# A change to a kernel

A Trainium2 kernel in raw Bass. Each change is traced through the code before it is run; then its result is given, and at the end why.

## The inputs

From the reference program:

~~~python
kernel_name = 'mk_xattn_ffn_d1_seqx_r4_b780c4'
~~~

The reference program's inputs, by name, type and shape:

~~~text
x: float32 [1, 2048, 256]
ctx_1024: float32 [1, 1601, 256]
L0_xattn_Wq: float32 [256, 256]
L0_xattn_bq: float32 [256]
L0_xattn_Wk: float32 [256, 256]
L0_xattn_bk: float32 [256]
L0_xattn_Wv: float32 [256, 256]
L0_xattn_bv: float32 [256]
L0_xattn_Wo: float32 [256, 256]
L0_xattn_bo: float32 [256]
L0_ffn_w1: float32 [1024, 256]
L0_ffn_b1: float32 [1024]
L0_ffn_w2: float32 [256, 1024]
L0_ffn_b2: float32 [256]
~~~

## The kernel

This version passes the check below. Parts that the changes do not touch are left out, as marked.

~~~python
from contextlib import ExitStack
import numpy as np
import concourse.bass as bass
from concourse import mybir
F32 = mybir.dt.float32
BF16 = mybir.dt.bfloat16
ALU = mybir.AluOpType
ACT = mybir.ActivationFunctionType
AX = mybir.AxisListType
P = 128
D = 256
DC = D // P
T = 2048
S = 1601
F = 1024
FB = F // P
BANK = 512
TOPK = 32
ROUNDS = TOPK // 8
TILES = T // P
PAIRS = TILES // 2
SB = -(-S // P)
S_LAST = S - (SB - 1) * P
SC = -(-S // BANK)
CHUNKS = [(c * BANK, min(BANK, S - c * BANK)) for c in range(SC)]
QUADS = [(g, min(g + 4, SB)) for g in range(0, SB, 4)]
NT = len(QUADS)
DV = D + 1
SCALE = float(D) ** -0.5
EPS = 1e-5
LOWEST = -3.4028234e38
MAGIC = 12582912.0
STEPS = 2 * ROUNDS
TURNS = 2 * NT + 1 + 1 + 4
RESULTS = 1 + 1 + 1 + 4 + 1
LOOP = (2, PAIRS - 1)
LAST_ROUND = PAIRS + 2
class Count:
    def __init__(self, per_round):
        self.per_round, self.before, self.loop = per_round, 0, None
    def next(self):
        n = self.before
        self.before += 1
        return n if self.loop is None else (self.loop - LOOP[0]) * self.per_round + n
    def enter(self, register):
        self.loop, self.entry = register, self.before
    def leave(self):
        assert self.before == self.entry + self.per_round
        self.loop = None
        self.before = self.entry + self.per_round * (LOOP[1] - LOOP[0])
def rounds(engine, do_round, counts=()):
    for r in range(LOOP[0]):
        do_round(r, r)
    with engine.Fori(LOOP[0], LOOP[1]) as r:
        for c in counts:
            c.enter(r)
        do_round(r, LOOP[0])
        for c in counts:
            c.leave()
    for r in range(LOOP[1], LAST_ROUND):
        do_round(r, r)
def build(nc, x, ctx, Wq, bq, Wk, bk, Wv, bv, Wo, bo, w1, b1, w2, b2, out):
    x_rows = x.rearrange("a t d -> (a t) d")
    out_rows = out.rearrange("a t d -> (a t) d")
    ctx_rows = ctx.rearrange("a s d -> (a s) d")
    with ExitStack() as stack:
        def sb(name, shape, dt=F32):
            return stack.enter_context(nc.sbuf_tensor(name, shape, dt))
        def sem(name):
            return stack.enter_context(nc.semaphore(name))
        score = [stack.enter_context(nc.psum_tensor(f"score{c}", [P, BANK], F32)) for c in range(SC)]
        turn = [stack.enter_context(nc.psum_tensor(f"turn{c}", [P, BANK], F32)) for c in range(2)]
        result = [stack.enter_context(nc.psum_tensor(f"result{c}", [P, BANK], F32)) for c in range(2)]
        prep = turn + result
        W4 = {n: sb(f"w_{n}", [P, DC, D]) for n in "qkvo"}
        WT = {n: sb(f"wt_{n}", [P, DC, D]) for n in "qkvo"}
# ... lines 77 to 79 left out
        w2T = sb("w2T", [P, FB, D], BF16)
        bq_col, bk_col, bv_col = (sb(n, [P, DC]) for n in ("bq_col", "bk_col", "bv_col"))
# ... lines 82 to 98 left out
        x_in = sb("x_in", [P, 2, D])
# ... lines 100 to 104 left out
        qT = sb("qT", [P, DC, 2 * P])
# ... lines 106 to 117 left out
        cen = sb("cen", [P, 2, D])
        cen_max = sb("cen_max", [P, 2])
# ... lines 120 to 126 left out
        row2 = sb("row2", [P, 8, 2])
        y2 = sb("y2", [P, 2, F])
        y2T = sb("y2T", [P, FB, 2 * P], BF16)
        x2b = sb("x2b", [P, 2, D])
        o_sb = sb("o_sb", [P, 2, D])
        wqk_in, wvo_in, ctx_in, wff_in, bias_in = (sem(n) for n in ("wqk_in", "wvo_in", "ctx_in", "wff_in", "bias_in"))
        x_in_done, x_res_in, stored = sem("x_in_done"), sem("x_res_in"), sem("stored")
        const_ready, ident_ready = sem("const_ready"), sem("ident_ready")
        prep_ready, prep_taken = sem("prep_ready"), sem("prep_taken")
        wsum_ready, ternary_ready, wscale_step = sem("wsum_ready"), sem("ternary_ready"), sem("wscale_step")
        ln1_step, ln1_row, xn_ready, q_ready = sem("ln1_step"), sem("ln1_row"), sem("xn_ready"), sem("q_ready")
        s_ready, s_copied, topk_step, max_ready = sem("s_ready"), sem("s_copied"), sem("topk_step"), sem("max_ready")
        e_ready, e_left_ready, p_ready = sem("e_ready"), sem("e_left_ready"), sem("p_ready")
        turned, turn_taken = sem("turned"), sem("turn_taken")
        result_ready, result_taken = sem("result_ready"), sem("result_taken")
        x2_step, xb_ready = sem("x2_step"), sem("xb_ready")
        row1_step, y1_ready, x2b_ready = sem("row1_step"), sem("y1_ready"), sem("x2b_ready")
        h_ready, g_ready, g_sq_ready, g_max_ready = sem("h_ready"), sem("g_ready"), sem("g_sq_ready"), sem("g_max_ready")
        row2_step, y2_ready, o_ready = sem("row2_step"), sem("y2_ready"), sem("o_ready")
        JOB_WQK = 0
        JOB_CTX = JOB_WQK + 2
        NCTX = -(-SB // 2)
        JOB_K = JOB_CTX + NCTX
        JOB_Q0 = JOB_K + SC * DC
        JOB_WVO = JOB_Q0 + 2
        JOB_V = JOB_WVO + 2
        JOB_VO = JOB_V + SC * DC
        JOB_MEAN = JOB_VO + NCTX
        JOB_W1 = JOB_MEAN + 1
        JOB_W2 = JOB_W1 + 4
        PREPS = JOB_W2 + 4
        ROW1, ROW2, X2S = 13, 8, 7
        waits_passed = {"pool": sem("pool_waits_passed"), "dve": sem("dve_waits_passed")}
        def wait_apart(engine, semaphore, value):
            engine.wait_ge(semaphore, value)
            if not isinstance(value, int):
                engine.sem_inc(waits_passed["pool" if engine.engine == nc.gpsimd.engine else "dve"], 1)
        block = stack.enter_context(nc.Block())
        @block.sync
        def _(sp):
            def w_load(n, W, s):
                sp.dma_start(W4[n][:, :, :], W.rearrange("(c p) d -> p c d", p=P)).then_inc(s, 16)
            w_load("k", Wk, wqk_in)
            w_load("q", Wq, wqk_in)
            full = SB - 1
            half = full // 2
            sp.dma_start(ctx_sb[:, 0:half, :],
                         ctx_rows[0:half * P, :].rearrange("(b p) d -> p b d", p=P)).then_inc(ctx_in, 16)
            for u in range(2):
                sp.dma_start(x_in[:, u, :], x_rows[u * P:(u + 1) * P, :]).then_inc(x_in_done, 16)
            sp.dma_start(ctx_sb[:, half:full, :],
                         ctx_rows[half * P:full * P, :].rearrange("(b p) d -> p b d", p=P)).then_inc(ctx_in, 16)
            sp.dma_start(ctx_sb[0:S_LAST, full, :], ctx_rows[full * P:S, :]).then_inc(ctx_in, 16)
            w_load("v", Wv, wvo_in)
            w_load("o", Wo, wvo_in)
            sp.dma_start(w1_sb[:, :, :], w1.rearrange("(b p) d -> p b d", p=P)).then_inc(wff_in, 16)
            sp.dma_start(w2_sb[:, :, :], w2.rearrange("(c p) f -> p c f", p=P)).then_inc(wff_in, 16)
            for u in range(2):
                sp.dma_start(x_res[:, u, :], x_rows[u * P:(u + 1) * P, :]).then_inc(x_res_in, 16)
            def do_round(r, stage):
                if stage + 1 < PAIRS:
                    for u in range(2):
                        sp.wait_ge(xn_ready, r * 2 + u + 1)
                        sp.dma_start(x_in[:, u, :], x_rows[bass.ds((r * 2 + 2 + u) * P, P), :]).then_inc(x_in_done, 16)
                if 1 <= stage < PAIRS:
                    for u in range(2):
                        sp.wait_ge(x2_step, (r * 2 - 2 + u) * X2S + 2)
                        sp.dma_start(x_res[:, u, :], x_rows[bass.ds((r * 2 + u) * P, P), :]).then_inc(x_res_in, 16)
                if stage >= 2:
                    for u in range(2):
                        sp.wait_ge(o_ready, (r - 2) * 2 + u + 1)
                        sp.dma_start(out_rows[bass.ds(((r - 2) * 2 + u) * P, P), :], o_sb[:, u, :]).then_inc(stored, 16)
            rounds(sp, do_round)
            sp.wait_ge(stored, 16 * TILES)
        @block.gpsimd
        def _(pool):
            pool.memset(ident[:, :], 0.0).then_inc(ident_ready, 1)
            pool.wait_ge(ident_ready, 1)
            pool.affine_select(out=ident[:, :], in_=ident[:, :], compare_op=ALU.not_equal, fill=1.0,
                               base=0, pattern=[[-1, P]], channel_multiplier=1).then_inc(ident_ready, 1)
            pool.memset(minus_half[:, :], -0.5).then_inc(const_ready, 1)
            pool.memset(minus_one[:, :], -1.0).then_inc(const_ready, 1)
# ... lines 209 to 211 left out
            pool.memset(vo[:, :, D:DV], 1.0).then_inc(const_ready, 1)
            pool.dma_start(bk_col[:, :], bk.rearrange("(c p) -> p c", p=P), allow_slow_non_contiguous=True).then_inc(bias_in, 16)
            pool.dma_start(bq_col[:, :], bq.rearrange("(c p) -> p c", p=P), allow_slow_non_contiguous=True).then_inc(bias_in, 16)
            pool.dma_start(bv_col[:, :], bv.rearrange("(c p) -> p c", p=P), allow_slow_non_contiguous=True).then_inc(bias_in, 16)
            pool.dma_start(bo_bc[:, :], bo.partition_broadcast(P)).then_inc(bias_in, 16)
            pool.dma_start(b1_bc[:, :], b1.partition_broadcast(P)).then_inc(bias_in, 16)
            pool.dma_start(b2_bc[:, :], b2.partition_broadcast(P)).then_inc(bias_in, 16)
            pool.wait_ge(const_ready, 6)
            def normalise(j):
                wait_apart(pool, ln1_step, (j + 1) * 4)
                pool.tensor_scalar(ln1_r[:, 0, :], ln1_mv[:, :, 1], EPS, None, ALU.add).then_inc(ln1_row, 1)
                pool.wait_ge(ln1_row, j * 2 + 1)
                pool.tensor_tensor(ln1_r[:, 1, :], ln1_r[:, 0, :], minus_half[:, :], ALU.pow).then_inc(ln1_row, 1)
                wait_apart(pool, ln1_row, j * 2 + 2)
                for u in range(2):
                    pool.tensor_scalar(xn[:, u, :], x_in[:, u, :], ln1_mv[:, u, 0:1], ln1_r[:, 1, u:u + 1],
                                       ALU.subtract, ALU.mult).then_inc(xn_ready, 1)
            def softmax_weights(t, u):
                pool.wait_ge(e_ready, t + 1)
                pool.wait_ge(e_left_ready, t + 1)
                pool.tensor_tensor(e_all[:, u, :], e_all[:, u, :], e_left[:, :], ALU.subtract).then_inc(p_ready, 1)
            def residual(j):
                for u in range(2):
                    if u == 0:
                        pool.wait_ge(x_res_in, (j + 1) * 32)
                        pool.wait_ge(bias_in, 6 * 16)
                    pool.tensor_tensor(x_res[:, u, :], x_res[:, u, :], bo_bc[:, :], ALU.add).then_inc(xb_ready, 1)
            def row_scales_1(j):
                mean_var, base = ln2_mv, j * ROW1
                wait_apart(pool, x2_step, (j + 1) * 2 * X2S)
                n = [0]
                def step(ins):
                    ins.then_inc(row1_step, 1)
                    n[0] += 1
                    wait_apart(pool, row1_step, base + n[0])
                ve, r1, r1s, vn, vne, r2, rr, z, zc, iz, sc, dq = (row1[:, k, :] for k in range(12))
                var = mean_var[:, :, 1]
                step(pool.tensor_scalar(ve, var, EPS, None, ALU.add))
                step(pool.tensor_tensor(r1, ve, minus_half[:, :], ALU.pow))
                step(pool.tensor_tensor(r1s, r1, r1, ALU.mult))
                step(pool.tensor_tensor(vn, r1s, var, ALU.mult))
                step(pool.tensor_scalar(vne, vn, EPS, None, ALU.add))
                step(pool.tensor_tensor(r2, vne, minus_half[:, :], ALU.pow))
                step(pool.tensor_tensor(rr, r1, r2, ALU.mult))
                step(pool.tensor_tensor(z, rr, cen_max[:, :], ALU.mult))
                step(pool.tensor_scalar(zc, z, 1e-5, None, ALU.max))
                step(pool.tensor_tensor(iz, zc, minus_one[:, :], ALU.pow))
                step(pool.tensor_scalar(iz, iz, 127.0, None, ALU.mult))
                step(pool.tensor_tensor(sc, iz, rr, ALU.mult))
                step(pool.tensor_scalar(dq, zc, 1.0 / 127.0, wmean[:, 0:1], ALU.mult, ALU.mult))
            def quantise_1(j):
                for u in range(2):
                    pool.tensor_scalar(y1[:, u, :], cen[:, u, :], row1[:, 10, u:u + 1], MAGIC,
                                       ALU.mult, ALU.add).then_inc(y1_ready, 1)
            def keep_residual(j):
                for u in range(2):
                    pool.tensor_tensor(x2b[:, u, :], x2[:, u, :], b2_bc[:, :], ALU.add).then_inc(x2b_ready, 1)
            def row_scales_2(j):
                base = j * ROW2
                pool.wait_ge(g_sq_ready, (j + 1) * 2)
                wait_apart(pool, g_max_ready, (j + 1) * 2)
                n = [0]
                def step(ins):
                    ins.then_inc(row2_step, 1)
                    n[0] += 1
                    wait_apart(pool, row2_step, base + n[0])
                ms, r, z, zc, iz, iz2, sc, dq = (row2[:, k, :] for k in range(8))
                step(pool.tensor_scalar(ms, g_ssq[:, :], 1.0 / F, EPS, ALU.mult, ALU.add))
                step(pool.tensor_tensor(r, ms, minus_half[:, :], ALU.pow))
                step(pool.tensor_tensor(z, r, g_max[:, :], ALU.mult))
                step(pool.tensor_scalar(zc, z, 1e-5, None, ALU.max))
                step(pool.tensor_tensor(iz, zc, minus_one[:, :], ALU.pow))
                step(pool.tensor_scalar(iz2, iz, 127.0, None, ALU.mult))
                step(pool.tensor_tensor(sc, iz2, r, ALU.mult))
                step(pool.tensor_scalar(dq, zc, 1.0 / 127.0, wmean[:, 1:2], ALU.mult, ALU.mult))
            normalise(0)
            residual(0)
            pool.wait_ge(wscale_step, 2)
            def do_round(r, stage):
                if 1 <= stage <= PAIRS:
                    softmax_weights(r * 2 - 1, 1)
                if 2 <= stage:
                    row_scales_2(r - 2)
                if stage + 1 < PAIRS:
                    if stage >= 1:
                        pass
                    pool.wait_ge(q_ready, (r + 1) * DC)
                    normalise(r + 1)
                if 1 <= stage <= PAIRS:
                    row_scales_1(r - 1)
                    quantise_1(r - 1)
                if stage < PAIRS:
                    softmax_weights(r * 2, 0)
                if 1 <= stage <= PAIRS:
                    if stage >= 2:
                        pool.wait_ge(o_ready, (r - 1) * 2)
                    keep_residual(r - 1)
                if 1 <= stage < PAIRS:
                    residual(r)
            rounds(pool, do_round)
        @block.scalar
        def _(act):
            def taken(n, dst, src, **how):
                act.wait_ge(prep_ready, n + 1)
                act.activation(dst, src, ACT.Identity, **how).then_inc(prep_taken, 1)
            def bank(n):
                return prep[n % 4]
            def copy_scores(t, u, c):
                at, n = CHUNKS[c]
                act.wait_ge(s_ready, t * SC + c + 1)
                act.activation(s_sb[:, u, at:at + n], score[c][:, 0:n], ACT.Copy).then_inc(s_copied, 1)
            def buffer_free(t, u):
                act.wait_ge(topk_step, (t - 2) * STEPS + 2)
                act.wait_ge(e_ready, t - 1)
            act.wait_ge(const_ready, 6)
            for k, n in enumerate("kq"):
                taken(JOB_WQK + k, WT[n][:, :, :], bank(JOB_WQK + k)[:, :].rearrange("p (c o) -> p c o", c=DC))
            for k in range(NCTX):
                n = min(2 * P, S - 2 * k * P)
                src = bank(JOB_CTX + k)[:, :].rearrange("p (c s) -> p c s", c=DC)[:, :, 0:n]
                taken(JOB_CTX + k, ctxT[:, :, 2 * k * P:2 * k * P + n], src)
            act.wait_ge(bias_in, 6 * 16)
            for k in range(SC * DC):
                (at, n), o = CHUNKS[k // DC], k % DC
                taken(JOB_K + k, kT[:, o, at:at + n], bank(JOB_K + k)[:, 0:n], bias=bk_col[:, o:o + 1])
            taken(JOB_Q0, xnT[:, :, :], bank(JOB_Q0)[:, :].rearrange("p (c t) -> p c t", c=DC))
            act.wait_ge(prep_ready, JOB_Q0 + 2)
            for o in range(DC):
                act.activation(qT[:, o, :], bank(JOB_Q0 + 1)[:, o * 2 * P:(o + 1) * 2 * P], ACT.Identity,
                               bias=bq_col[:, o:o + 1]).then_inc(q_ready, 1)
            for c in range(SC):
                copy_scores(0, 0, c)
# ... lines 344 to 347 left out
            for k in range(SC * DC):
                (at, n), o = CHUNKS[k // DC], k % DC
                if k == 0:
                    act.wait_ge(prep_ready, JOB_K)
                taken(JOB_V + k, vT[:, o, at:at + n], bank(JOB_V + k)[:, 0:n], bias=bv_col[:, o:o + 1])
            for k in range(NCTX):
# ... lines 354 to 364 left out
            turns = Count(TURNS)
            def take_turn(dst, cols, parts=1, bias=None):
                k = turns.before % 2
                act.wait_ge(turned, turns.next() + 1)
                src = turn[k][0:dst.shape[0], 0:cols]
                if parts > 1:
                    src = src.rearrange("p (b n) -> p b n", b=parts)
                if bias is None:
                    act.activation(dst, src, ACT.Copy).then_inc(turn_taken, 1)
                else:
                    act.activation(dst, src, ACT.Identity, bias=bias).then_inc(turn_taken, 1)
            def take_weights(q):
                lo, hi = QUADS[q]
                rows = P if hi < SB else S_LAST
                take_turn(pT[0:rows, lo * P:hi * P], (hi - lo) * P)
            def exp_left(t, u):
                act.wait_ge(topk_step, (t + 1) * STEPS)
                if u or not isinstance(t, int) or t > 0:
                    act.wait_ge(p_ready, t)
                act.activation(e_left[:, :], s_left[:, u, :], ACT.Exp, bias=neg_max[:, u:u + 1],
                               scale=SCALE).then_inc(e_left_ready, 1)
            def exp_all(t, u, old):
                act.wait_ge(max_ready, t + 1)
                if old:
                    act.wait_ge(turned, old)
                act.activation(e_all[:, u, :], s_sb[:, u, :], ACT.Exp, bias=neg_max[:, u:u + 1],
                               scale=SCALE).then_inc(e_ready, 1)
            def do_round(r, stage):
                if 1 <= stage <= PAIRS:
                    exp_left(r * 2 - 1, 1)
                if 1 <= stage < PAIRS:
                    buffer_free(r * 2 + 1, 1)
                    for c in range(SC):
                        copy_scores(r * 2 + 1, 1, c)
                if stage + 1 < PAIRS:
                    take_turn(xnT[:, :, :], 2 * D, DC)
                if stage < PAIRS:
                    exp_all(r * 2, 0, None)
                if 1 <= stage <= PAIRS:
                    for q in range(NT):
                        take_weights(q)
                if stage >= 2:
                    act.wait_ge(row2_step, (r - 1) * ROW2)
                    for u in range(2):
                        act.activation(y2[:, u, :], g[:, u, :], ACT.Identity, scale=row2[:, 6, u:u + 1],
                                       bias=magic_col[:, 0:1]).then_inc(y2_ready, 1)
                    for u in range(2):
                        for h in range(2):
                            take_turn(y2T[:, h * 4:h * 4 + 4, u * P:(u + 1) * P], BANK, 4, unmagic_col[:, 0:1])
                if stage < PAIRS:
                    exp_left(r * 2, 0)
                if stage + 1 < PAIRS:
                    buffer_free(r * 2 + 2, 0)
                    for c in range(SC):
                        copy_scores(r * 2 + 2, 0, c)
                if 1 <= stage <= PAIRS:
                    take_turn(y1T[:, :, :], 2 * D, DC, unmagic_col[:, 0:1])
                if stage < PAIRS:
                    exp_all(r * 2 + 1, 1, None)
                    for q in range(NT):
                        take_weights(q)
                if 1 <= stage <= PAIRS:
                    for u in range(2):
                        act.wait_ge(h_ready, ((r - 1) * 2 + u + 1) * 2)
                        act.activation(g[:, u, :], g[:, u, :], ACT.Gelu).then_inc(g_ready, 1)
                    for u in range(2):
                        act.wait_ge(g_ready, (r - 1) * 2 + u + 1)
                        if u or stage >= 2:
                            act.wait_ge(g_sq_ready, (r - 1) * 2 + u)
                        act.activation(g_sq[:, :], g[:, u, :], ACT.Square,
                                       accum_out=g_ssq[:, u:u + 1]).then_inc(g_sq_ready, 1)
            rounds(act, do_round, [turns])
        @block.vector
        def _(dve):
            def ln1_stats(j):
                dve.wait_ge(x_in_done, (j + 1) * 32)
                for u in range(2):
                    dve.bn_stats(ln1_part[:, u, :], x_in[:, u, :]).then_inc(ln1_step, 1)
                for u in range(2):
                    wait_apart(dve, ln1_step, j * 4 + u + 1)
                    dve.bn_aggr(ln1_mv[:, u, :], ln1_part[:, u, :]).then_inc(ln1_step, 1)
            def topk_round(t, u, k):
                src = s_left if k else s_sb
                if k == 0:
                    wait_apart(dve, s_copied, (t + 1) * SC)
                else:
                    wait_apart(dve, topk_step, t * STEPS + 2 * k)
                dve.max(best[:, u, k, :], src[:, u, :]).then_inc(topk_step, 1)
                wait_apart(dve, topk_step, t * STEPS + 2 * k + 1)
                dve.match_replace(s_left[:, u, :], best[:, u, k, :], src[:, u, :], LOWEST).then_inc(topk_step, 1)
                if k == 0:
                    dve.tensor_scalar(neg_max[:, u:u + 1], best[:, u, 0, 0:1], -SCALE, None,
                                      ALU.mult).then_inc(max_ready, 1)
            results = Count(RESULTS)
            def take_result():
                k = results.before % 2
                dve.wait_ge(result_ready, results.next() + 1)
                return result[k]
            def queries(j):
                bank = take_result()
                for o in range(DC):
                    dve.tensor_scalar(qT[:, o, :], bank[:, o * 2 * P:(o + 1) * 2 * P], bq_col[:, o:o + 1], None,
                                      ALU.add).then_inc(q_ready, 1)
                dve.wait_ge(q_ready, (j + 1) * DC)
                dve.nop().then_inc(result_taken, 1)
            def attended(t, u):
                base = t * X2S
                bank = take_result()
                dve.wait_ge(xb_ready, t + 1)
                dve.reciprocal(inv_sum[:, u:u + 1], bank[:, D:DV]).then_inc(x2_step, 1)
                dve.wait_ge(x2_step, base + 1)
                dve.scalar_tensor_tensor(x2[:, u, :], bank[:, 0:D], inv_sum[:, u:u + 1], x_res[:, u, :],
                                         ALU.mult, ALU.add).then_inc(x2_step, 1)
                dve.wait_ge(x2_step, base + 2)
                dve.bn_stats(ln2_part[:, u, :], x2[:, u, :]).then_inc(x2_step, 1)
                wait_apart(dve, x2_step, base + 3)
                dve.bn_aggr(ln2_mv[:, u, :], ln2_part[:, u, :]).then_inc(x2_step, 1)
                dve.wait_ge(x2_step, base + 4)
                dve.tensor_scalar(cen[:, u, :], x2[:, u, :], ln2_mv[:, u, 0:1], None,
                                  ALU.subtract).then_inc(x2_step, 1)
                dve.wait_ge(x2_step, base + 5)
                dve.tensor_reduce(cen_max[:, u:u + 1], cen[:, u, :], AX.X, ALU.max, apply_absolute_value=True).then_inc(x2_step, 1)
                dve.wait_ge(x2_step, base + 6)
                dve.nop().then_inc(x2_step, 1)
                dve.nop().then_inc(result_taken, 1)
            def hidden(j):
                dve.wait_ge(row1_step, (j + 1) * ROW1)
                for u in range(2):
                    for h in range(2):
                        bank = take_result()
                        dve.scalar_tensor_tensor(g[:, u, h * BANK:(h + 1) * BANK], bank[:, :], row1[:, 11, u:u + 1],
                                                 b1_bc[:, h * BANK:(h + 1) * BANK], ALU.mult,
                                                 ALU.add).then_inc(h_ready, 1)
                        dve.wait_ge(h_ready, j * 4 + u * 2 + h + 1)
                        dve.nop().then_inc(result_taken, 1)
            def gelu_max(j):
                for u in range(2):
                    dve.wait_ge(g_ready, j * 2 + u + 1)
                    dve.tensor_reduce(g_max[:, u:u + 1], g[:, u, :], AX.X, ALU.max, apply_absolute_value=True).then_inc(g_max_ready, 1)
            def outputs(j):
                bank = take_result()
                dve.wait_ge(x2b_ready, (j + 1) * 2)
                if not isinstance(j, int) or j > 0:
                    dve.wait_ge(stored, j * 32)
                for u in range(2):
                    dve.scalar_tensor_tensor(o_sb[:, u, :], bank[:, u * D:(u + 1) * D], row2[:, 7, u:u + 1],
                                             x2b[:, u, :], ALU.mult, ALU.add).then_inc(o_ready, 1)
                dve.wait_ge(o_ready, (j + 1) * 2)
                dve.nop().then_inc(result_taken, 1)
            ln1_stats(0)
            dve.wait_ge(wff_in, 32)
            for k, w in enumerate((w1_sb, w2_sb)):
                dve.tensor_reduce(wsum[:, k:k + 1], w[:, :, :], AX.XY, ALU.add,
                                  apply_absolute_value=True).then_inc(wsum_ready, 1)
            dve.wait_ge(prep_ready, JOB_MEAN + 1)
            dve.tensor_scalar(wmean[:, :], prep[JOB_MEAN % 4][:, 0:2], 1.0 / (D * F), 1e-5,
                              ALU.mult, ALU.max).then_inc(wscale_step, 1)
            dve.wait_ge(wscale_step, 1)
            dve.reciprocal(winv[:, :], wmean[:, :]).then_inc(wscale_step, 1)
            dve.wait_ge(wscale_step, 2)
            for k, w in enumerate((w1_sb, w2_sb)):
                dve.tensor_scalar(w[:, :, :], w[:, :, :], winv[:, k:k + 1], MAGIC, ALU.mult,
                                  ALU.add).then_inc(wscale_step, 1)
                dve.wait_ge(wscale_step, 3 + k)
                dve.tensor_scalar(w[:, :, :], w[:, :, :], MAGIC + 1.0, MAGIC - 1.0, ALU.min,
                                  ALU.max).then_inc(ternary_ready, 1)
            def do_round(r, stage):
                if 2 <= stage:
                    gelu_max(r - 2)
                if stage + 1 < PAIRS:
                    ln1_stats(r + 1)
                if stage < PAIRS:
                    topk_round(r * 2, 0, 0)
                if 1 <= stage <= PAIRS:
                    attended(r * 2 - 2, 0)
                if stage < PAIRS:
                    topk_round(r * 2, 0, 1)
                if stage + 1 < PAIRS:
                    queries(r + 1)
                if stage < PAIRS:
                    topk_round(r * 2, 0, 2)
                    topk_round(r * 2, 0, 3)
                if 1 <= stage <= PAIRS:
                    attended(r * 2 - 1, 1)
                if stage < PAIRS:
                    topk_round(r * 2 + 1, 1, 0)
                if stage >= 2:
                    outputs(r - 2)
                if stage < PAIRS:
                    topk_round(r * 2 + 1, 1, 1)
                if 1 <= stage <= PAIRS:
                    hidden(r - 1)
                if stage < PAIRS:
                    topk_round(r * 2 + 1, 1, 2)
                    topk_round(r * 2 + 1, 1, 3)
            rounds(dve, do_round, [results])
        @block.tensor
        def _(pe):
            def prep_bank(n):
                if n >= 4:
                    pe.wait_ge(prep_taken, taken_before(n - 3))
                return prep[n % 4]
            def taken_before(n):
                return n - (n > JOB_Q0 + 1) - (n > JOB_MEAN)
            def prep_turn(n, blocks):
                bank = prep_bank(n)
                for k, (src, at) in enumerate(blocks):
                    rows = src.shape[0]
                    ins = pe.transpose(bank[:, at:at + rows], src, ident[0:rows, 0:rows])
                ins.then_inc(prep_ready, 1)
            def weights_T(n, name):
                prep_turn(n, [(W4[name][:, o, c * P:(c + 1) * P], c * D + o * P) for c in range(DC) for o in range(DC)])
            def project(n0, w):
                for k in range(SC * DC):
                    (at, n), o = CHUNKS[k // DC], k % DC
                    bank = prep_bank(n0 + k)
                    for c in range(DC):
                        ins = pe.matmul(bank[:, 0:n], WT[w][:, c, o * P:(o + 1) * P], ctxT[:, c, at:at + n],
                                        start=(c == 0), stop=(c == DC - 1))
                    ins.then_inc(prep_ready, 1)
            def scores(t, u, c):
                at, n = CHUNKS[c]
                if u or not isinstance(t, int) or t > 0:
                    pe.wait_ge(s_copied, (t - 1) * SC + c + 1)
                for k in range(DC):
                    ins = pe.matmul(score[c][:, 0:n], qT[:, k, u * P:(u + 1) * P], kT[:, k, at:at + n],
                                    start=(k == 0), stop=(k == DC - 1))
                ins.then_inc(s_ready, 1)
# ... lines 593 to 650 left out
            def turn_bank():
                k, first = turns.before % 2, turns.loop is None and turns.before < 2
                n = turns.next()
                if not first:
                    pe.wait_ge(turn_taken, n - 1)
                return turn[k]
            def result_bank():
                k, first = results.before % 2, results.loop is None and results.before < 2
                n = results.next()
                if not first:
                    pe.wait_ge(result_taken, n - 1)
                return result[k]
            def turn_weights(u, q):
                bank = turn_bank()
                lo, hi = QUADS[q]
                for b in range(lo, hi):
                    n = P if b < SB - 1 else S_LAST
                    ins = pe.transpose(bank[0:n, (b - lo) * P:(b - lo + 1) * P],
                                       e_all[:, u, b * P:b * P + n], ident[:, :])
                ins.then_inc(turned, 1)
            def weighted(bank, q, landed):
                pe.wait_ge(turn_taken, landed)
                lo, hi = QUADS[q]
                for b in range(lo, hi):
                    n = P if b < SB - 1 else S_LAST
                    ins = pe.matmul(bank[:, 0:DV], pT[0:n, b * P:(b + 1) * P], vo[0:n, b, :],
                                    start=(b == 0), stop=(b == SB - 1))
                return ins
            def turn_y2(u, h):
                bank = turn_bank()
                for k in range(4):
                    ins = pe.transpose(bank[:, k * P:(k + 1) * P], y2[:, u, (h * 4 + k) * P:(h * 4 + k + 1) * P],
                                       ident[:, :])
                ins.then_inc(turned, 1)
            def turn_pair(src):
                bank = turn_bank()
                for c in range(DC):
                    for u in range(2):
                        ins = pe.transpose(bank[:, c * D + u * P:c * D + (u + 1) * P], src[:, u, c * P:(c + 1) * P],
                                           ident[:, :])
                ins.then_inc(turned, 1)
            def turned_so_far():
                n = turns.before
                return n if turns.loop is None else (turns.loop - LOOP[0]) * TURNS + n
            def do_round(r, stage):
                if 1 <= stage < PAIRS:
                    for c in range(SC):
                        scores(r * 2 + 1, 1, c)
                if stage + 1 < PAIRS:
                    pe.wait_ge(xn_ready, (r + 2) * 2)
                    turn_pair(xn)
                    bank = result_bank()
                    pe.wait_ge(turn_taken, turned_so_far())
                    for o in range(DC):
                        for c in range(DC):
                            ins = pe.matmul(bank[:, o * 2 * P:(o + 1) * 2 * P], WT["q"][:, c, o * P:(o + 1) * P],
                                            xnT[:, c, :], start=(c == 0), stop=(c == DC - 1))
                    ins.then_inc(result_ready, 1)
                if 1 <= stage <= PAIRS:
                    pe.wait_ge(p_ready, r * 2)
                    landed = turned_so_far()
                    for q in range(NT):
                        turn_weights(1, q)
                    bank = result_bank()
                    for q in range(NT):
                        ins = weighted(bank, q, landed + q + 1)
                    ins.then_inc(result_ready, 1)
                if stage >= 2:
                    for u in range(2):
                        pe.wait_ge(y2_ready, (r - 2) * 2 + u + 1)
                        for h in range(2):
                            turn_y2(u, h)
                    bank = result_bank()
                    for u in range(2):
                        pe.wait_ge(turn_taken, turned_so_far() - 2 + 2 * u)
                        for b in range(FB):
                            ins = pe.matmul(bank[:, u * D:(u + 1) * D], y2T[:, b, u * P:(u + 1) * P], w2T[:, b, :],
                                            start=(b == 0), stop=(b == FB - 1))
                    ins.then_inc(result_ready, 1)
                if stage + 1 < PAIRS:
                    pe.wait_ge(q_ready, (r + 2) * DC)
                    for c in range(SC):
                        scores(r * 2 + 2, 0, c)
                if 1 <= stage <= PAIRS:
                    pe.wait_ge(y1_ready, r * 2)
                    turn_pair(y1)
                    landed = turned_so_far()
                    for u in range(2):
                        for h in range(2):
                            bank = result_bank()
                            if u == h == 0:
                                pe.wait_ge(turn_taken, landed)
                            for c in range(DC):
                                ins = pe.matmul(bank[:, :], y1T[:, c, u * P:(u + 1) * P],
                                                w1T[:, c, h * BANK:(h + 1) * BANK], start=(c == 0), stop=(c == DC - 1))
                            ins.then_inc(result_ready, 1)
                if stage < PAIRS:
                    pe.wait_ge(p_ready, r * 2 + 1)
# ... lines 749 to 752 left out
                    for q in range(NT):
                        ins = weighted(bank, q, landed + q + 1)
                    ins.then_inc(result_ready, 1)
            rounds(pe, do_round, [turns, results])
_INS = ["x", "ctx_1024", "L0_xattn_Wq", "L0_xattn_bq", "L0_xattn_Wk", "L0_xattn_bk", "L0_xattn_Wv", "L0_xattn_bv",
        "L0_xattn_Wo", "L0_xattn_bo", "L0_ffn_w1", "L0_ffn_b1", "L0_ffn_w2", "L0_ffn_b2"]
def kernel(**inputs):
# ... lines 760 to 763 left out
    for name in _INS:
        a = np.ascontiguousarray(inputs[name])
        arrays[f"in_{name}"] = a
        args.append(nc.dram_tensor(f"in_{name}", a.shape, mybir.dt.from_np(a.dtype), kind="ExternalInput").ap())
    args.append(nc.dram_tensor("out", (1, T, D), F32, kind="ExternalOutput").ap())
# ... lines 769 to 772 left out
~~~

## The check

Each version is built for the chip and then run in the instruction-level simulator with its race detector on. The run must end, and the outputs must be finite and agree with the reference within bounds. A version can fail by a data race, a semaphore race, a deadlock, NaN or inf, wrong values, a read of memory that it has not written, or a refusal by the build. The simulator fills memory that was never written with NaN and refuses most reads of bytes that still belong to an earlier tile.

## Change 1, to the kernel above

~~~diff
--- before.py
+++ after.py
@@ -31,9 +31,9 @@
 LOWEST = -3.4028234e38
 MAGIC = 12582912.0
 STEPS = 2 * ROUNDS
-TURNS = 2 * NT + 1 + 1 + 4
-RESULTS = 1 + 1 + 1 + 4 + 1
-LOOP = (2, PAIRS - 1)
+TURNS = 1 + 2 + NT + 4 + 1 + NT
+RESULTS = 1 + 1 + 2 + 4
+LOOP = (2, PAIRS - 2)
 LAST_ROUND = PAIRS + 2
 class Count:
     def __init__(self, per_round):
@@ -137,12 +137,12 @@
         ln1_step, ln1_row, xn_ready, q_ready = sem("ln1_step"), sem("ln1_row"), sem("xn_ready"), sem("q_ready")
         s_ready, s_copied, topk_step, max_ready = sem("s_ready"), sem("s_copied"), sem("topk_step"), sem("max_ready")
         e_ready, e_left_ready, p_ready = sem("e_ready"), sem("e_left_ready"), sem("p_ready")
-        turned, turn_taken = sem("turned"), sem("turn_taken")
+        turned, turn_taken, xn_turned = sem("turned"), sem("turn_taken"), sem("xn_turned")
         result_ready, result_taken = sem("result_ready"), sem("result_taken")
         x2_step, xb_ready = sem("x2_step"), sem("xb_ready")
         row1_step, y1_ready, x2b_ready = sem("row1_step"), sem("y1_ready"), sem("x2b_ready")
-        h_ready, g_ready, g_sq_ready, g_max_ready = sem("h_ready"), sem("g_ready"), sem("g_sq_ready"), sem("g_max_ready")
-        row2_step, y2_ready, o_ready = sem("row2_step"), sem("y2_ready"), sem("o_ready")
+        g_ready, g_sq_ready, g_max_ready = sem("g_ready"), sem("g_sq_ready"), sem("g_max_ready")
+        row2_step, y2_ready = sem("row2_step"), sem("y2_ready")
         JOB_WQK = 0
         JOB_CTX = JOB_WQK + 2
         NCTX = -(-SB // 2)
@@ -155,7 +155,11 @@
         JOB_W1 = JOB_MEAN + 1
         JOB_W2 = JOB_W1 + 4
         PREPS = JOB_W2 + 4
-        ROW1, ROW2, X2S = 13, 8, 7
+        ROW1, ROW2, X2S = 13, 8, 5
+        def taken_h(j, u):
+            return j * RESULTS + 4 + 2 * u
+        def taken_out(j, u):
+            return j * RESULTS + 9 + u
         waits_passed = {"pool": sem("pool_waits_passed"), "dve": sem("dve_waits_passed")}
         def wait_apart(engine, semaphore, value):
             engine.wait_ge(semaphore, value)
@@ -183,18 +187,21 @@
             sp.dma_start(w2_sb[:, :, :], w2.rearrange("(c p) f -> p c f", p=P)).then_inc(wff_in, 16)
             for u in range(2):
                 sp.dma_start(x_res[:, u, :], x_rows[u * P:(u + 1) * P, :]).then_inc(x_res_in, 16)
+            def load_x(j):
+                for u in range(2):
+                    sp.wait_ge(xn_ready, j * 2 + u - 1)
+                    sp.dma_start(x_in[:, u, :], x_rows[bass.ds((j * 2 + u) * P, P), :]).then_inc(x_in_done, 16)
+            load_x(1)
             def do_round(r, stage):
-                if stage + 1 < PAIRS:
-                    for u in range(2):
-                        sp.wait_ge(xn_ready, r * 2 + u + 1)
-                        sp.dma_start(x_in[:, u, :], x_rows[bass.ds((r * 2 + 2 + u) * P, P), :]).then_inc(x_in_done, 16)
+                if stage + 2 < PAIRS:
+                    load_x(r + 2)
                 if 1 <= stage < PAIRS:
                     for u in range(2):
                         sp.wait_ge(x2_step, (r * 2 - 2 + u) * X2S + 2)
                         sp.dma_start(x_res[:, u, :], x_rows[bass.ds((r * 2 + u) * P, P), :]).then_inc(x_res_in, 16)
                 if stage >= 2:
                     for u in range(2):
-                        sp.wait_ge(o_ready, (r - 2) * 2 + u + 1)
+                        sp.wait_ge(result_taken, taken_out(r - 2, u))
                         sp.dma_start(out_rows[bass.ds(((r - 2) * 2 + u) * P, P), :], o_sb[:, u, :]).then_inc(stored, 16)
             rounds(sp, do_round)
             sp.wait_ge(stored, 16 * TILES)
@@ -286,17 +293,14 @@
                 step(pool.tensor_scalar(dq, zc, 1.0 / 127.0, wmean[:, 1:2], ALU.mult, ALU.mult))
             normalise(0)
             residual(0)
+            pool.wait_ge(prep_ready, JOB_Q0 + 1)
+            normalise(1)
             pool.wait_ge(wscale_step, 2)
             def do_round(r, stage):
                 if 1 <= stage <= PAIRS:
                     softmax_weights(r * 2 - 1, 1)
                 if 2 <= stage:
                     row_scales_2(r - 2)
-                if stage + 1 < PAIRS:
-                    if stage >= 1:
-                        pass
-                    pool.wait_ge(q_ready, (r + 1) * DC)
-                    normalise(r + 1)
                 if 1 <= stage <= PAIRS:
                     row_scales_1(r - 1)
                     quantise_1(r - 1)
@@ -304,10 +308,13 @@
                     softmax_weights(r * 2, 0)
                 if 1 <= stage <= PAIRS:
                     if stage >= 2:
-                        pool.wait_ge(o_ready, (r - 1) * 2)
+                        pool.wait_ge(result_taken, taken_out(r - 2, 1))
                     keep_residual(r - 1)
                 if 1 <= stage < PAIRS:
                     residual(r)
+                if stage + 2 < PAIRS:
+                    pool.wait_ge(xn_turned, r + 1)
+                    normalise(r + 2)
             rounds(pool, do_round)
         @block.scalar
         def _(act):
@@ -398,6 +405,8 @@
                         copy_scores(r * 2 + 1, 1, c)
                 if stage + 1 < PAIRS:
                     take_turn(xnT[:, :, :], 2 * D, DC)
+                    for o in range(DC):
+                        take_turn(qT[:, o, :], 2 * P, 1, bq_col[:, o:o + 1])
                 if stage < PAIRS:
                     exp_all(r * 2, 0, None)
                 if 1 <= stage <= PAIRS:
@@ -425,7 +434,7 @@
                         take_weights(q)
                 if 1 <= stage <= PAIRS:
                     for u in range(2):
-                        act.wait_ge(h_ready, ((r - 1) * 2 + u + 1) * 2)
+                        act.wait_ge(result_taken, taken_h(r - 1, u))
                         act.activation(g[:, u, :], g[:, u, :], ACT.Gelu).then_inc(g_ready, 1)
                     for u in range(2):
                         act.wait_ge(g_ready, (r - 1) * 2 + u + 1)
@@ -457,61 +466,49 @@
                                       ALU.mult).then_inc(max_ready, 1)
             results = Count(RESULTS)
             def take_result():
-                k = results.before % 2
-                dve.wait_ge(result_ready, results.next() + 1)
-                return result[k]
-            def queries(j):
-                bank = take_result()
-                for o in range(DC):
-                    dve.tensor_scalar(qT[:, o, :], bank[:, o * 2 * P:(o + 1) * 2 * P], bq_col[:, o:o + 1], None,
-                                      ALU.add).then_inc(q_ready, 1)
-                dve.wait_ge(q_ready, (j + 1) * DC)
-                dve.nop().then_inc(result_taken, 1)
+                k, n = results.before % 2, results.next() + 1
+                dve.wait_ge(result_ready, n)
+                return result[k], n
             def attended(t, u):
                 base = t * X2S
-                bank = take_result()
+                bank, taken = take_result()
                 dve.wait_ge(xb_ready, t + 1)
                 dve.reciprocal(inv_sum[:, u:u + 1], bank[:, D:DV]).then_inc(x2_step, 1)
                 dve.wait_ge(x2_step, base + 1)
                 dve.scalar_tensor_tensor(x2[:, u, :], bank[:, 0:D], inv_sum[:, u:u + 1], x_res[:, u, :],
-                                         ALU.mult, ALU.add).then_inc(x2_step, 1)
-                dve.wait_ge(x2_step, base + 2)
+                                         ALU.mult, ALU.add).then_inc(result_taken, 1)
+                dve.wait_ge(result_taken, taken)
                 dve.bn_stats(ln2_part[:, u, :], x2[:, u, :]).then_inc(x2_step, 1)
-                wait_apart(dve, x2_step, base + 3)
+                wait_apart(dve, x2_step, base + 2)
                 dve.bn_aggr(ln2_mv[:, u, :], ln2_part[:, u, :]).then_inc(x2_step, 1)
-                dve.wait_ge(x2_step, base + 4)
+                dve.wait_ge(x2_step, base + 3)
                 dve.tensor_scalar(cen[:, u, :], x2[:, u, :], ln2_mv[:, u, 0:1], None,
                                   ALU.subtract).then_inc(x2_step, 1)
-                dve.wait_ge(x2_step, base + 5)
-                dve.tensor_reduce(cen_max[:, u:u + 1], cen[:, u, :], AX.X, ALU.max, apply_absolute_value=True).then_inc(x2_step, 1)
-                dve.wait_ge(x2_step, base + 6)
-                dve.nop().then_inc(x2_step, 1)
-                dve.nop().then_inc(result_taken, 1)
+                dve.wait_ge(x2_step, base + 4)
+                dve.tensor_reduce(cen_max[:, u:u + 1], cen[:, u, :], AX.X, ALU.max,
+                                  apply_absolute_value=True).then_inc(x2_step, 1)
             def hidden(j):
                 dve.wait_ge(row1_step, (j + 1) * ROW1)
                 for u in range(2):
                     for h in range(2):
-                        bank = take_result()
+                        bank, _ = take_result()
                         dve.scalar_tensor_tensor(g[:, u, h * BANK:(h + 1) * BANK], bank[:, :], row1[:, 11, u:u + 1],
                                                  b1_bc[:, h * BANK:(h + 1) * BANK], ALU.mult,
-                                                 ALU.add).then_inc(h_ready, 1)
-                        dve.wait_ge(h_ready, j * 4 + u * 2 + h + 1)
-                        dve.nop().then_inc(result_taken, 1)
+                                                 ALU.add).then_inc(result_taken, 1)
             def gelu_max(j):
                 for u in range(2):
                     dve.wait_ge(g_ready, j * 2 + u + 1)
                     dve.tensor_reduce(g_max[:, u:u + 1], g[:, u, :], AX.X, ALU.max, apply_absolute_value=True).then_inc(g_max_ready, 1)
             def outputs(j):
-                bank = take_result()
                 dve.wait_ge(x2b_ready, (j + 1) * 2)
                 if not isinstance(j, int) or j > 0:
                     dve.wait_ge(stored, j * 32)
                 for u in range(2):
-                    dve.scalar_tensor_tensor(o_sb[:, u, :], bank[:, u * D:(u + 1) * D], row2[:, 7, u:u + 1],
-                                             x2b[:, u, :], ALU.mult, ALU.add).then_inc(o_ready, 1)
-                dve.wait_ge(o_ready, (j + 1) * 2)
-                dve.nop().then_inc(result_taken, 1)
+                    bank, _ = take_result()
+                    dve.scalar_tensor_tensor(o_sb[:, u, :], bank[:, 0:D], row2[:, 7, u:u + 1],
+                                             x2b[:, u, :], ALU.mult, ALU.add).then_inc(result_taken, 1)
             ln1_stats(0)
+            ln1_stats(1)
             dve.wait_ge(wff_in, 32)
             for k, w in enumerate((w1_sb, w2_sb)):
                 dve.tensor_reduce(wsum[:, k:k + 1], w[:, :, :], AX.XY, ALU.add,
@@ -531,16 +528,12 @@
             def do_round(r, stage):
                 if 2 <= stage:
                     gelu_max(r - 2)
-                if stage + 1 < PAIRS:
-                    ln1_stats(r + 1)
                 if stage < PAIRS:
                     topk_round(r * 2, 0, 0)
                 if 1 <= stage <= PAIRS:
                     attended(r * 2 - 2, 0)
                 if stage < PAIRS:
                     topk_round(r * 2, 0, 1)
-                if stage + 1 < PAIRS:
-                    queries(r + 1)
                 if stage < PAIRS:
                     topk_round(r * 2, 0, 2)
                     topk_round(r * 2, 0, 3)
@@ -556,6 +549,9 @@
                     hidden(r - 1)
                 if stage < PAIRS:
                     topk_round(r * 2 + 1, 1, 2)
+                if stage + 2 < PAIRS:
+                    ln1_stats(r + 2)
+                if stage < PAIRS:
                     topk_round(r * 2 + 1, 1, 3)
             rounds(dve, do_round, [results])
         @block.tensor
@@ -699,13 +695,17 @@
                 if stage + 1 < PAIRS:
                     pe.wait_ge(xn_ready, (r + 2) * 2)
                     turn_pair(xn)
-                    bank = result_bank()
-                    pe.wait_ge(turn_taken, turned_so_far())
+                    landed = turned_so_far()
                     for o in range(DC):
+                        bank = turn_bank()
+                        if o == 0:
+                            pe.wait_ge(turn_taken, landed)
+                            pe.sem_inc(xn_turned, 1)
                         for c in range(DC):
-                            ins = pe.matmul(bank[:, o * 2 * P:(o + 1) * 2 * P], WT["q"][:, c, o * P:(o + 1) * P],
+                            ins = pe.matmul(bank[:, 0:2 * P], WT["q"][:, c, o * P:(o + 1) * P],
                                             xnT[:, c, :], start=(c == 0), stop=(c == DC - 1))
-                    ins.then_inc(result_ready, 1)
+                        ins.then_inc(turned, 1)
+                    queries_landed = turned_so_far()
                 if 1 <= stage <= PAIRS:
                     pe.wait_ge(p_ready, r * 2)
                     landed = turned_so_far()
@@ -720,15 +720,15 @@
                         pe.wait_ge(y2_ready, (r - 2) * 2 + u + 1)
                         for h in range(2):
                             turn_y2(u, h)
-                    bank = result_bank()
-                    for u in range(2):
+                    for u in range(2):
+                        bank = result_bank()
                         pe.wait_ge(turn_taken, turned_so_far() - 2 + 2 * u)
                         for b in range(FB):
-                            ins = pe.matmul(bank[:, u * D:(u + 1) * D], y2T[:, b, u * P:(u + 1) * P], w2T[:, b, :],
+                            ins = pe.matmul(bank[:, 0:D], y2T[:, b, u * P:(u + 1) * P], w2T[:, b, :],
                                             start=(b == 0), stop=(b == FB - 1))
-                    ins.then_inc(result_ready, 1)
+                        ins.then_inc(result_ready, 1)
                 if stage + 1 < PAIRS:
-                    pe.wait_ge(q_ready, (r + 2) * DC)
+                    pe.wait_ge(turn_taken, queries_landed)
                     for c in range(SC):
                         scores(r * 2 + 2, 0, c)
                 if 1 <= stage <= PAIRS:
~~~

### Trace

1. The hunks in order.
 - `TURNS` becomes 1+2+4+4+1+4 = 16, `RESULTS` becomes 8, and `LOOP` becomes (2, 6).
 - Semaphores: `xn_turned` is new; `h_ready` and `o_ready` go.
 - `X2S` goes from 7 to 5; `taken_h` and `taken_out` give values of `result_taken`.
 - SP: `load_x` prefetches x one pair earlier; stores wait on `taken_out`.
 - Pool: `normalise(1)` moves into the setup, `normalise(r + 2)` goes to the round's end behind `xn_turned`, and `keep_residual` waits on `taken_out`.
 - ACT: two more turns write `qT`; Gelu waits on `taken_h`.
 - DVE: `queries` and all nops go; the PSUM readers increment `result_taken` themselves; `outputs` takes two banks; `ln1_stats` moves earlier.
 - PE: the query matmuls use turn banks, and the outputs use two result banks.

2. Sizes: T = 2048 gives TILES = 16, PAIRS = 8, LAST_ROUND = 10. Rounds 0 and 1 are unrolled, 2 to 5 are the loop, and 6 to 9 are unrolled. SB = 13, so NT = 4. Inside the loop r + 2 is at most 7, so `stage + 2 < PAIRS`, decided with stage 2, is true for each trip; round 6 drops it. The loop bound fits the new condition.

3. Do turns agree between PE and ACT? PE in a middle round: xn, q, q, four weights, four y2, one y1, four weights: 16. ACT takes xnT, two qT, four weights, four y2T, y1T, four weights: the same order. Round 0 has 3+4 = 7 and round 1 has 3+4+1+4 = 12, so the loop is entered at 19 on both sides. Sixteen is even, so `turns.before % 2` keeps its parity in each trip. `pe.wait_ge(turn_taken, n - 1)` means that use n−2 was taken. This closes.

4. Can `qT` be overwritten while scores read it? PE issues `scores(r * 2 + 1, 1, c)` before the query matmuls, and ACT writes `qT` only after their `turned` increments. The Trainium skill's TensorE page states that matmuls start and end in program order, so the older scores are over. Readers of the new `qT` wait `turn_taken` at `queries_landed`, which covers both writes.

5. Does the earlier x load race? `load_x(1)` waits `xn_ready` 1 and 2, so `normalise(0)` has read each half. `ln1_stats(1)` waits `x_in_done` 64, behind both of these, so `ln1_mv` is not rewritten under `normalise(0)`. `normalise(1)` overwrites `xn` after `prep_ready` JOB_Q0 + 1, the xn transposes by the job numbering; the PE lines of that job are left out. Later, `pe.sem_inc(xn_turned, 1)` is a sequencer instruction, but it stands behind `pe.wait_ge(turn_taken, landed)`, so ACT has already taken the transposes. Round r brings it to r + 1, the value that Pool awaits.

6. `x2_step` now counts reciprocal, bn_stats, bn_aggr, cen, cen_max: 5. SP's value of 2 past the base is bn_stats, which follows `dve.wait_ge(result_taken, taken)`; the x2 write that reads `x_res` is therefore complete. `row_scales_1` waits 10 per pair, and that includes `cen_max`. No gap here.

7. Now the numbers of `result_taken`. DVE order per round is attended u=0, attended u=1, two outputs, four hidden. PE's order is att1, out, out, four hidden, then att0 for the next DVE round. Round 1 on DVE: att0 is 1, att1 is 2, hidden 3 to 6. `taken_h(0, 0)` = 4 and `taken_h(0, 1)` = 6 fit. Round 2: attended 7 and 8, outputs 9 and 10, hidden 11 to 14. `taken_out(0, u)` = 9 and 10 fit; `taken_h(1, u)` = 12 and 14 fit.

8. A middle trip, round 5: it starts after 6 + 3·8 = 30, so attended is 31 and 32, and outputs 33 and 34. `taken_out(3, 0)` = 24 + 9 = 33. It fits.

9. Round 8: it starts after 6 + 6·8 = 54. Attended is 55 and 56, outputs 57 and 58, hidden 59 to 62. `taken_out(6, 1)` = 48 + 10 = 58, for SP and for Pool's `keep_residual(7)`. `taken_h(7, 1)` = 56 + 6 = 62. Both fit.

10. Does the last round, 9, still fit? DVE's attended stands under `1 <= stage <= PAIRS`, and stage 9 skips both. `outputs(7)` therefore makes counts 63 and 64. SP in round 9 executes `sp.wait_ge(result_taken, taken_out(r - 2, u))` with j = 7: 7·8 + 9 = 65, then 66. The formula assumes the two attended increments that round 9 does not have.

11. Could another increment bring it to 65? Printed ones: 16 attended, 16 outputs, 32 hidden, 64 in all. The nops on `result_taken` are deleted from `attended`, `hidden`, `outputs` and `queries`. The whole vector block is printed. The left-out ACT and PE lines lie outside the diff; any increment there would shift every earlier match found in steps 7 to 9. So SP waits at 64 for 65, never stores the last pair, and the closing `stored` wait at 256 stands behind it.

12. Does something stop sooner or race? `hidden(j)` rewrites `g` after `outputs(j - 1)` took results that depend on `y2_ready`, hence after ACT read `g`. `o_sb` is rewritten after `stored` at 32j, and `x2b` after the matching `taken_out`. Result banks: `result_bank` waits n − 1, and each increment is attached to the reading instruction, so the bank is free. DVE's `bn_stats` waits for the x2 write. These close.

13. Forecast: the rounds up to 8 look ordered, and DVE reaches 64 in round 9. The SP wait for 65 is then unreachable on every schedule, so the run is expected to end in a hang at the last pair's stores.

Verdict before the run: it deadlocks (chance of passing: 3 in 100).

### Result

The version deadlocked.

~~~text
DeadlockException: Deadlock detected!
simulate(): machine quiescent with 5 timeline(s) still parked — deadlock:
  The program has branches, so an instruction said to be still to come may never run.
  Core 0: SP is stuck at I-193 (DMACopy, kernel.py:205): result_taken (Sem130) is 64 and must be >= 65. Everything found on this core that adds to it has run; DVE I-1800 (TensorScalarPtr, kernel.py:508) is the last in program order.
  Core 0: PL is stuck at I-2951 (EventSemaphore, just after kernel.py:293): barrier_Pool_Activation_PE_DVE_SP_gather (Sem96) is 3 and must be >= 4. SP I-2948 (Drain, just after kernel.py:205) would add 1, but comes 3 instructions after I-193, where SP is stuck.
  Core 0: DVE is stuck at I-2947 (EventSemaphore, just after kernel.py:508): barrier_Pool_Activation_PE_DVE_SP_release (Sem97) is 0 and must be >= 1. PL I-2952 (EventSemaphore) would add 4, but comes 1 instruction after I-2951, where PL is stuck.
  Core 0: ACT is stuck at I-2943 (EventSemaphore, just after kernel.py:382): barrier_Pool_Activation_PE_DVE_SP_release (Sem97) is 0 and must be >= 1. PL I-2952 (EventSemaphore) would add 4, but comes 1 instruction after I-2951, where PL is stuck.
  Core 0: PE is stuck at I-2945 (EventSemaphore, just after kernel.py:727): barrier_Pool_Activation_PE_DVE_SP_release (Sem97) is 0 and must be >= 1. PL I-2952 (EventSemaphore) would add 4, but comes 1 instruction after I-2951, where PL is stuck.
~~~

## Trying a fix

Step 10 found it: SP's 65 is `taken_out(7, 0)`, while DVE's last `outputs` increment, line 508, makes 64; the barrier waits follow from SP. For pair `PAIRS - 1` the formula must drop two. Pool's use ends at pair 6, so only the helper needs mending.

~~~diff
--- before.py
+++ after.py
@@ -160,5 +160,6 @@
             return j * RESULTS + 4 + 2 * u
         def taken_out(j, u):
-            return j * RESULTS + 9 + u
+            last = isinstance(j, int) and j == PAIRS - 1
+            return j * RESULTS + (7 if last else 9) + u
         waits_passed = {"pool": sem("pool_waits_passed"), "dve": sem("dve_waits_passed")}
         def wait_apart(engine, semaphore, value):
~~~

SP's last two waits become 63 and 64, exactly the two `outputs(7)` increments, so each half is stored after its own write and `stored` reaches 256. Loop trips pass a register, for pairs 0 to 3, and keep 9, as do pairs 4 to 6. The remaining risk is a race or wrong values that the deadlock hid; the other counts were traced and fit, so passing is likely. Chance of passing: 90 in 100.

The patched version passed the check.

The run confirms the repair under the simulator's schedule: SP passes its last two waits and the outputs agree with the reference; the patched version was not run on a chip. The patch cures the fault, since the awaited counts now equal the increments of the two `outputs(7)` writes. It adds no wait and gives up no part of the change. Among the printed uses of `taken_out`, only SP's reaches the last pair.

## Why change 1 failed

The rule comes from the code: a wait on a running total is met only if the program's increments add up to at least the value it asks for. In the kernel before the change SP's stores waited on `o_ready`, which only `outputs` raised, so rounds that skip `attended` could not shift the count.

A chip would hang as well, with the last pair unstored (not run): no printed instruction supplies the missing increment, and the Trainium skill's page on debugging hangs names an unsatisfiable semaphore wait as a usual cause.

The trace in hindsight. The forecast of the deadlock was right. Step 10 decided it, and step 11's total of 64 holds. The counts at the round starts hold too: 30 before round 5 and 54 before round 8.

Step 5 left the PE lines of job JOB_Q0 open, and step 11 argued past left-out lines without seeing them. The message settles the latter: everything found that adds to `result_taken` had run. The pass of the patched version shows no race under the simulator's schedule in what steps 4 to 6 and 12 examined; it settles nothing about the chip.

To carry over. When a dedicated semaphore is replaced by a formula on a shared running count in a software pipeline, evaluate the formula for the draining rounds too, where some of the counted work is skipped.
